# A change to a kernel

A Trainium2 kernel in Tile for eight cores. Each change is traced through the code before it is run; then its result is given, and at the end why.

## The inputs

From the reference program:

~~~python
kernel_name = 'mk_seq_preln_d1_jaxref_r8_d914cf'
_drawn_inputs = setup_float32
def setup_float32(seed: int=0):
    np.random.seed(seed)
    _w = jnp.asarray
    def _L0_attn_setup():
        import jax, jax.numpy as jnp
        import numpy as np
        N_HEADS = 16
        HEAD_DIM = 64
        DIM = 128
        BATCH = 2
        SEQ = 256
        key = jax.random.key(0)
        ks = jax.random.split(key, 6)
        hd = N_HEADS * HEAD_DIM
        scale_in = 1.0 / np.sqrt(DIM)
        scale_out = 1.0 / np.sqrt(hd)
        return {'x': jax.random.normal(ks[0], (BATCH, SEQ, DIM), dtype=jnp.float32), 'Wq': jax.random.normal(ks[1], (DIM, hd), dtype=jnp.float32) * scale_in, 'Wk': jax.random.normal(ks[2], (DIM, hd), dtype=jnp.float32) * scale_in, 'Wv': jax.random.normal(ks[3], (DIM, hd), dtype=jnp.float32) * scale_in, 'Wo': jax.random.normal(ks[4], (hd, DIM), dtype=jnp.float32) * scale_out, 'bo': jnp.zeros((DIM,), dtype=jnp.float32)}
    _L0_attn_in = _L0_attn_setup()
    def _L0_ffn_setup():
        import jax, jax.numpy as jnp
        import numpy as np
        NUM_EXPERTS = 160
        TOP_K = 8
        ROUTED_SCALE = 2.5
        HIDDEN = 128
        INTER = 64
        key = jax.random.key(0)
        ks = jax.random.split(key, 7)
        B, S = (1, 256)
        return {'hidden_states': jax.random.normal(ks[0], (B, S, HIDDEN), dtype=jnp.float32), 'router_w': jax.random.normal(ks[1], (NUM_EXPERTS, HIDDEN), dtype=jnp.float32) * 0.02, 'expert_bias': jnp.zeros((NUM_EXPERTS,), dtype=jnp.float32), 'w_gate': jax.random.normal(ks[2], (NUM_EXPERTS, INTER, HIDDEN), dtype=jnp.float32) * 0.02, 'w_down': jax.random.normal(ks[3], (NUM_EXPERTS, HIDDEN, INTER), dtype=jnp.float32) * 0.02, 'w_gate_shared': jax.random.normal(ks[4], (INTER, HIDDEN), dtype=jnp.float32) * 0.02, 'w_down_shared': jax.random.normal(ks[5], (HIDDEN, INTER), dtype=jnp.float32) * 0.02}
    _L0_ffn_in = _L0_ffn_setup()
    _d = {'L0_attn_x': _L0_attn_in['x'], 'L0_attn_Wq': _L0_attn_in['Wq'], 'L0_attn_Wk': _L0_attn_in['Wk'], 'L0_attn_Wv': _L0_attn_in['Wv'], 'L0_attn_Wo': _L0_attn_in['Wo'], 'L0_attn_bo': _L0_attn_in['bo'], 'L0_ffn_router_w': _L0_ffn_in['router_w'], 'L0_ffn_expert_bias': _L0_ffn_in['expert_bias'], 'L0_ffn_w_gate': _L0_ffn_in['w_gate'], 'L0_ffn_w_down': _L0_ffn_in['w_down'], 'L0_ffn_w_gate_shared': _L0_ffn_in['w_gate_shared'], 'L0_ffn_w_down_shared': _L0_ffn_in['w_down_shared']}
    _x0 = _d['L0_attn_x']
    _d['L0_attn_x'] = jax.random.normal(jax.random.fold_in(jax.random.key(0), 1), (16, 256, 128), dtype=_x0.dtype)
    del _x0
    return _d
def setup_float32(seed=0):
    import zlib
    import numpy as np
    out = dict(_drawn_inputs(seed))
    spreads = {'L0_attn_bo': (0.0, 0.1), 'L0_ffn_expert_bias': (0.0, 0.578)}
    factors = {'L0_ffn_router_w': 3.685,
     'L0_ffn_w_gate': 3.522,
     'L0_ffn_w_down': 3.508,
     'L0_ffn_w_gate_shared': 3.117,
     'L0_ffn_w_down_shared': 3.07}
    for name, (base, spread) in spreads.items():
        noise = np.random.default_rng([zlib.crc32(name.encode()), seed]).standard_normal(out[name].shape)
        drawn = base * np.exp(spread * noise) if base else spread * noise
        out[name] = jnp.asarray(drawn.astype(out[name].dtype))
    for name, factor in factors.items():
        out[name] = (out[name] * factor).astype(out[name].dtype)
    return out
def setup_inputs():
    return {k: jnp.asarray(v).astype(jnp.bfloat16) for k, v in setup_float32(0).items()}
~~~

## The kernel

This version passes the check below.

~~~python
import re
import concourse.bass as bass
from concourse import mybir
from concourse.masks import make_identity
BF = mybir.dt.bfloat16
F32 = mybir.dt.float32
ACTF = mybir.ActivationFunctionType
ALU = mybir.AluOpType
AX = mybir.AxisListType
ORDER = """
Ln1 xT0 Lo1 xTc0 k02 q03 k02e k00 Lm1 v01 q03e v11 k00e v01e wg1 v11e q01 wg1e q00 q01e k01 q00e v10 k01e wd0 k03 v10e wd0e A1 A5 k03e E1
xT1 wg0 xTc1 q02 wg0e E5 q13 k10 A7 k10e q13e sw A0 E7 swc q12 k13 q12e E0 v00 A3 k13e v21 q02e A4 v00e E3 k12 v21e wd1 B1 k12e A2 E4 B5
wd1e B0 Na1 Na5 B3 E2 Nb1 A10 Na0 Nb5 v31 Na3 Nb0 E10 B4 Nb3 A15 Na4 B2 Nb4 v31e q10 Na2 A6 E15 Nb2 q11 q10e T0 E6 q11e B10 k11 T0e A12 A11
k11e E12 B15 O0 Na10 Na15 Nb10 E11 v20 Nb15 A13 X0 v30 La0 E13 B7 B11 v30e A9 v20e A14 Na11 Na7 B6 Nb11 E9 Lb0 B13 Nb7 B12 Na13 E14 Na6 R0
Na12 A8 Nb13 Nb6 B9 E8 Rc0 Nb12 T1 Na9 Nb9 S10 L0 G0 Ss0 T1e B8 Lg0 G1 Na8 Ka0 O1 Th0 Nb8 Pb0 B14 gt0 X1 U0 S20 T2 Kb0 gs0 C0 U1 Sx0 G2 Na14
C0e U2 G3 FLa Nb14 U3 G4 La1 T3 T2e U4 G5 T3e O2 U5 Lb1 O3 M0 G6 X2 X3 R1 G7 La2 U6 D0 Rc1 M1 U7 FLb L1 S11 G8 FLc Lg1 D1 M2 Ss1 Th1 G9 U8
Ka1 D2 M3 Pb1 S21 G10 U9 Kb1 D3 Sx1 M4 U10 C1 G11 Lb2 C1e D4 M5 gt1 U11 G12 gs1 R2 D5 U12 M6 G13 Rc2 M7 D6 U13 S12 La3 G14 Ss2 L2 M8 D7 U14
G15 Lg2 M9 Th2 D8 Pb2 Lb3 U15 G16 Ka2 R3 D9 M10 U16 G17 Kb2 F0 D10 gt2 Rc3 U17 M11 G18 gs2 S13 C2 U18 D11 C2e M12 G19 Ss3 L3 G20 M13 U19 D12
Lg3 M14 U20 S23 S22 G21 Ka3 D13 Th3 U21 Sx3 D14 Sx2 M15 G22 gt3 Pb3 M16 G23 U22 D15 gs3 D16 U23 M17 G24 Kb3 D17 M18 U24 G25 M19 C3 D18 U25
M20 G26 C3e D19 M21 U26 G27 F1 M22 D20 U27 G28 M23 D21 U28 G29 M24 D22 U29 D23 M25 G30 M26 G31 U30 D24 D25 U31 M27 G32 M28 D26 U32 G33 M29
D27 U33 G34 M30 D28 U34 D29 M31 D30 F2 M32 G35 G36 M33 U35 D31 D32 U36 M34 G37 M35 D33 U37 G38 M36 D34 U38 G39 M37 D35 U39 D36 M38 D37 M39
D38 D39 F3
"""
ENG = dict(p.split(":") for p in """
q00e:A k00e:D q01e:D k01e:D q02e:A k02e:A q03e:A k03e:D v00e:D v01e:A v10e:D v11e:D q10e:D k10e:D q11e:D k11e:D q12e:D k12e:D q13e:A k13e:D
v20e:A v21e:D v30e:D v31e:A wg0e:D wd0e:A wg1e:A wd1e:D T0e:D C0e:D T1e:D C1e:D T2e:D C2e:D T3e:D C3e:A
""".split())
SHIFT = 40.0
MESH = ("core_a", "core_b", "hbm")
def input_shard_spec():
    return {
        "L0_attn_x": (MESH, None, None),
        "L0_ffn_w_gate": (MESH, None, None),
        "L0_ffn_w_down": (MESH, None, None),
    }
def kernel(tc, ins, outs):
    nc = tc.nc
    x_in = ins["L0_attn_x"]
    out = outs[0]
    NT, NB, H, D, E, NP = 4, 2, 16, 64, 160, 8
    groups = [list(range(8))]
    from contextlib import ExitStack
    ctx = ExitStack()
    with ctx:
        const = ctx.enter_context(tc.tile_pool(name="const", bufs=1))
        work = ctx.enter_context(tc.tile_pool(name="work", bufs=2))
        pexp = ctx.enter_context(tc.tile_pool(name="pexp", bufs=5))
        cbp = ctx.enter_context(tc.tile_pool(name="cbp", bufs=12))
        moe = ctx.enter_context(tc.tile_pool(name="moe", bufs=3))
        dram = ctx.enter_context(tc.tile_pool(name="dram", bufs=1, space=bass.MemoryType.DRAM))
        ps2 = ctx.enter_context(tc.tile_pool(name="ps2", bufs=2, space=bass.MemoryType.PSUM))
        ps1 = ctx.enter_context(tc.tile_pool(name="ps1", bufs=4, space=bass.MemoryType.PSUM))
        eps = const.tile([128, 1], F32, name="eps")
        sq = const.tile([128, 1], F32, name="sq")
        nc.vector.memset(eps[:], 1e-5)
        nc.scalar.activation(sq[:], eps[:], ACTF.Sqrt)
        x_sb = const.tile([128, NT, 128], BF, name="x_sb")
        nc.sync.dma_start(out=x_sb[:, 0:2, :].rearrange("p t d -> p (t d)"), in_=x_in[0, :, :].rearrange("(p t) d -> p (t d)", t=2))
        nc.scalar.dma_start(out=x_sb[:, 2:4, :], in_=x_in[1, :, :].rearrange("(t p) d -> p t d", t=2))
        wq = const.tile([128, 1024], BF, name="wq")
        wk = const.tile([128, 1024], BF, name="wk")
        wv = const.tile([128, 1024], BF, name="wv")
        nc.scalar.dma_start(out=wq[:], in_=ins["L0_attn_Wq"][:, :])
        nc.sync.dma_start(out=wk[:], in_=ins["L0_attn_Wk"][:, :])
        nc.scalar.dma_start(out=wv[:], in_=ins["L0_attn_Wv"][:, :])
        wg_n = const.tile([128, 10, 128], BF, name="wg_n")
        nc.sync.dma_start(out=wg_n[:], in_=ins["L0_ffn_w_gate"][:, :, :].rearrange("e i h -> (e i) h").rearrange("(p f) h -> p f h", f=10))
        wd_n = const.tile([128, 20, 64], BF, name="wd_n")
        nc.sync.dma_start(out=wd_n[:], in_=ins["L0_ffn_w_down"][:, :, :].rearrange("e h i -> h e i"))
        bo_b = const.tile([128, 128], BF, name="bo_b")
        nc.sync.dma_start(out=bo_b[:], in_=ins["L0_attn_bo"][:].partition_broadcast(128))
        rw_a = const.tile([128, 128], BF, name="rw_a")
        rw_b = const.tile([128, 128], BF, name="rw_b")
        nc.sync.dma_start(out=rw_a[:], in_=ins["L0_ffn_router_w"][0:128, :])
        nc.gpsimd.memset(rw_b[:], 0.0)
        nc.sync.dma_start(out=rw_b[0:32, :], in_=ins["L0_ffn_router_w"][128:160, :])
        wo = const.tile([128, 8, 128], BF, name="wo")
        nc.sync.dma_start(out=wo[:], in_=ins["L0_attn_Wo"][:, :].rearrange("(k p) d -> p k d", p=128))
        wgs = const.tile([128, 128], BF, name="wgs")
        wds = const.tile([128, 128], BF, name="wds")
        nc.gpsimd.memset(wgs[64:128, :], 0.0)
        nc.gpsimd.memset(wds[:, 64:128], 0.0)
        nc.sync.dma_start(out=wgs[0:64, :], in_=ins["L0_ffn_w_gate_shared"][:, :])
        nc.sync.dma_start(out=wds[:, 0:64], in_=ins["L0_ffn_w_down_shared"][:, :])
        eb_b = const.tile([128, E], BF, name="eb_b")
        nc.sync.dma_start(out=eb_b[:], in_=ins["L0_ffn_expert_bias"][:].partition_broadcast(128))
        ident = const.tile([128, 128], BF, name="ident")
        make_identity(nc, ident[:])
        mhalf = const.tile([128, NT], F32, name="mhalf")
        warm = const.tile([128, 512], BF, name="warm")
        va = [[const.tile([128, 8, 65], BF, name=f"va{t}{h}") for h in range(2)] for t in range(NT)]
        xn = const.tile([128, NT, 128], BF, name="xn")
        xnT = [const.tile([128, 256], BF, name=f"xnT{b}") for b in range(NB)]
        wmine = [const.tile([128, 10, 128], BF, name=f"wmine{h}") for h in range(2)]
        wallg = const.tile([128, 8, 1280], BF, name="wallg")
        walld = const.tile([128, 8, 1280], BF, name="walld")
        qT = [[const.tile([128, 2, 256], BF, name=f"qT{b}{h}") for h in range(4)] for b in range(NB)]
        kT = [[const.tile([128, 2, 256], BF, name=f"kT{b}{h}") for h in range(4)] for b in range(NB)]
        xb = [const.tile([128, 128], F32, name=f"xb{g}") for g in range(NT)]
        smallT = const.tile([128, 4, 128], BF, name="smallT")
        x1 = [const.tile([128, 128], F32, name=f"x1{g}") for g in range(NT)]
        gs = [const.tile([128, 1], F32, name=f"gs{g}") for g in range(NT)]
        x2T = [const.tile([128, 128], BF, name=f"x2T{g}") for g in range(NT)]
        rcs = const.tile([128, NT, H], F32, name="rcs")
        ob = [const.tile([128, 2, 128], BF, name=f"ob{b}") for b in range(NB)]
        oall = [const.tile([128, 8, 256], BF, name="oall0")] + [const.tile([64, 8, 2, 128], BF, name=f"oall{i}") for i in (1, 2)]
        cw0 = const.tile([128, 208], BF, name="cw0")
        nc.gpsimd.memset(cw0[:, 160:208], 0.0)
        cdr = [dram.tile([E, 128], BF, name=f"cdr{g}") for g in range(1, NT)]
        cbq = []
        ones = const.tile([128, 128], BF, name="ones")
        good = const.tile([128, 2], BF, name="good")
        goods = const.tile([128, 8, 2], BF, name="goods")
        flag = const.tile([1, 1], mybir.dt.int32, name="flag")
        DQ = [nc.sync]
        st = {}
        def ln_stats(src, n, root=False):
            stt = work.tile([128, n, 6], F32, name="ln_st", tag="ln_st")
            for i in range(n):
                nc.vector.bn_stats(out=stt[:, i, :], in_=src[:, i, :])
            return ln_rest(stt, n, root)
        def ln_rest(stt, n, root=False):
            mv = work.tile([128, n, 2], F32, name="ln_mv", tag="ln_mv")
            for i in range(n):
                nc.vector.bn_aggr(out=mv[:, i, :], in_=stt[:, i, :])
            if root:
                sd = work.tile([128, n], F32, name="ln_sd", tag="ln_sd")
                nc.scalar.activation(sd[:], mv[:, :, 1], ACTF.Sqrt, bias=eps[:])
                return mv, sd
            ve = work.tile([128, n], F32, name="ln_ve", tag="ln_ve")
            nc.vector.tensor_scalar_add(ve[:], mv[:, :, 1], 1e-5)
            rs = work.tile([128, n], F32, name="ln_rs", tag="ln_rs")
            nc.gpsimd.tensor_tensor(out=rs[:], in0=ve[:], in1=mhalf[:, 0:n], op=ALU.pow)
            return mv, rs
        def ln_apply(src, dst, n, mv, rs, eng=nc.vector):
            for i in range(n):
                eng.tensor_scalar(
                    out=dst[:, i, :],
                    in0=src[:, i, :],
                    scalar1=mv[:, i, 0:1],
                    scalar2=rs[:, i : i + 1],
                    op0=ALU.subtract,
                    op1=ALU.mult,
                )
        def evac(n, dst, src):
            if ENG[n] == "A":
                nc.scalar.copy(dst, src)
            else:
                nc.vector.tensor_copy(dst, src)
        def Ln(b):
            stt = st["ln1"] = work.tile([128, 2, 6], F32, name="ln_st", tag="ln_st")
            for i in range(2):
                nc.vector.bn_stats(out=stt[:, i, :], in_=x_sb[:, 2 + i, :])
        def Lo(b):
            st["ln1"] = ln_rest(st["ln1"], 2)
            for i in range(NT):
                nc.gpsimd.tensor_tensor(out=xb[i][:], in0=x_sb[:, i, :], in1=bo_b[:], op=ALU.add)
        def Lm(b):
            ln_apply(x_sb[:, 2:4, :], xn[:, 2:4, :], 2, *st.pop("ln1"))
        def xT(b):
            pt = st["xT", b] = ps1.tile([128, 256], BF, name="pt", tag="one")
            for i in range(2):
                nc.tensor.transpose(pt[:, i * 128 : (i + 1) * 128], xn[:, 2 * b + i, :], ident[:])
        def xTc(b):
            nc.vector.tensor_copy(xnT[b][:], st.pop(("xT", b))[:])
        def q(b, u, w=wq, key="q"):
            ps = st[key, b, u] = ps1.tile([128, 2, 256], F32, name="qk", tag="one")
            for j in range(2):
                p = 2 * u + j
                nc.tensor.matmul(ps[:, j, :], lhsT=w[:, p * 128 : (p + 1) * 128], rhs=xnT[b][:], start=True, stop=True)
        def k(b, u):
            q(b, u, wk, "k")
        def qe(b, u):
            evac(f"q{b}{u}e", qT[b][u][:], st.pop(("q", b, u))[:])
        def ke(b, u):
            evac(f"k{b}{u}e", kT[b][u][:], st.pop(("k", b, u))[:])
        def v(t, h):
            ps = st["v", t, h] = ps1.tile([128, 512], F32, name="vv", tag="one")
            tt = t % 2 * 128
            nc.tensor.matmul(ps[:], lhsT=xnT[t // 2][:, tt : tt + 128], rhs=wv[:, h * 512 : (h + 1) * 512], start=True, stop=True)
        def ve(t, h):
            evac(f"v{t}{h}e", va[t][h][:, :, 0:64], st.pop(("v", t, h))[:].rearrange("p (h d) -> p h d", d=64))
        def wg(h):
            pw = st["wg", h] = ps1.tile([128, 5, 128], BF, name="pw", tag="one")
            for i in range(5):
                nc.tensor.transpose(pw[:, i, :], wg_n[:, 5 * h + i, :], ident[:])
        def wd(h):
            pw = st["wd", h] = ps1.tile([128, 5, 128], BF, name="pw", tag="one")
            for i in range(5):
                t = 5 * h + i
                nc.tensor.transpose(pw[:, i, :], wd_n[:, 2 * t : 2 * t + 2, :].rearrange("p a i -> p (a i)"), ident[:])
        def wge(h):
            view = wmine[0][:].rearrange("p k f -> p (k f)").rearrange("p (q f) -> p f q", f=10)
            evac(f"wg{h}e", view[:, 5 * h : 5 * h + 5, :], st.pop(("wg", h))[:])
            gather("g")
        def wde(h):
            evac(f"wd{h}e", wmine[1][:, 5 * h : 5 * h + 5, :], st.pop(("wd", h))[:])
            gather("d")
        def gather(which):
            st["n", which] = st.get(("n", which), 0) + 1
            for i, (w, dst) in enumerate((("g", wallg), ("d", walld))):
                if st.get(("n", w)) == 2 and (w == "g" or st.get(("n", "g")) == 3):
                    st["n", w] = 3
                    with tc.collective(replica_groups=groups, shared_outs=[dst[:]], sems=1) as cc:
                        (recv,) = cc.sems
                        inc = cc.remote_dma_broadcast_einops(
                            dst[:], wmine[i][:].rearrange("p k f -> p (k f)"), remote_sem=recv, repeat="R p f -> S p R f"
                        )
                        cc.wait_inc(recv, inc, acquire=[dst[:]])
        def sw():
            pr = st["sw"] = ps1.tile([128, 4, 128], BF, name="pr", tag="one")
            for i, w in enumerate((rw_a, rw_b, wgs, wds)):
                nc.tensor.transpose(pr[:, i, :], w[:], ident[:])
        def swc():
            pr = st.pop("sw")
            nc.vector.tensor_copy(smallT[:], pr[:])
        def A(n):
            g, u = divmod(n, 4)
            b, it = divmod(g, 2)
            ps = st["A", n] = ps2.tile([128, 2, 512], F32, name="s_ji", tag="two")
            for pp in range(2):
                for jt in range(2):
                    for o in range(2):
                        r = slice(64 * o, 64 * o + 64)
                        c0 = (2 * pp + jt) * 128
                        nc.tensor.matmul(
                            ps[:, o, c0 : c0 + 128],
                            lhsT=kT[b][u][r, pp, jt * 128 : jt * 128 + 128],
                            rhs=qT[b][u][r, pp, it * 128 : it * 128 + 128],
                            start=True,
                            stop=True,
                        )
        def E_(n):
            e = st["E", n] = pexp.tile([128, 2, 512], BF, name="pT", tag="pT")
            nc.scalar.activation(e[:], st.pop(("A", n))[:], ACTF.Exp, scale=0.125, bias=-SHIFT)
        def B(n):
            g, u = divmod(n, 4)
            b, it = divmod(g, 2)
            e = st.pop(("E", n))
            po = st["B", n] = ps1.tile([128, 4, 65], F32, name="po", tag="one")
            for c in range(4):
                pp, o = divmod(c, 2)
                h = 4 * u + c
                for jt in range(2):
                    c0 = (2 * pp + jt) * 128
                    nc.tensor.matmul(
                        po[:, c, :],
                        lhsT=e[:, o, c0 : c0 + 128],
                        rhs=va[2 * b + jt][h // 8][:, h % 8, :],
                        start=(jt == 0),
                        stop=(jt == 1),
                    )
        def Na(n):
            g, u = divmod(n, 4)
            nc.vector.reciprocal(rcs[:, g, 4 * u : 4 * u + 4].unsqueeze(2), st["B", n][:, :, 64:65])
        def Nb(n):
            g, u = divmod(n, 4)
            if ("at", g) not in st:
                st["at", g] = work.tile([128, 1024], BF, name="a_sb", tag="a_sb", bufs=4)
            nc.vector.tensor_tensor(
                out=st["at", g][:, u * 256 : (u + 1) * 256].rearrange("p (c d) -> p c d", d=64),
                in0=st.pop(("B", n))[:, :, 0:64],
                in1=rcs[:, g, 4 * u : 4 * u + 4].unsqueeze(2).to_broadcast([128, 4, 64]),
                op=ALU.mult,
            )
        def T(g):
            pa = st["T", g] = ps1.tile([128, 8, 128], BF, name="pa", tag="one")
            at = st.pop(("at", g))
            for i in range(8):
                nc.tensor.transpose(pa[:, i, :], at[:, i * 128 : (i + 1) * 128], ident[:])
        def Te(g):
            st["aT", g] = work.tile([128, 8, 128], BF, name="aT", tag="aT")
            evac(f"T{g}e", st["aT", g][:], st.pop(("T", g))[:])
        def O(g):
            aT = st.pop(("aT", g))
            pw_ = st["O", g] = ps1.tile([128, 128], F32, name="pwo", tag="one")
            for i in range(8):
                nc.tensor.matmul(pw_[:], lhsT=aT[:, i, :], rhs=wo[:, i, :], start=(i == 0), stop=(i == 7))
        def X(g):
            nc.vector.tensor_tensor(out=x1[g][:], in0=st.pop(("O", g))[:], in1=xb[g][:], op=ALU.add)
        def La(g):
            st["ln", g] = ln_stats(x1[g][:].unsqueeze(1), 1)
        def Lb(g):
            x2 = st["x2", g] = work.tile([128, 1, 128], BF, name="x2", tag="x2")
            ln_apply(x1[g][:].unsqueeze(1), x2, 1, *st.pop(("ln", g)))
        def R(g):
            pt = st["R", g] = ps1.tile([128, 128], BF, name="pt2", tag="one")
            nc.tensor.transpose(pt[:], st.pop(("x2", g))[:, 0, :], ident[:])
        def Rc(g):
            nc.vector.tensor_copy(x2T[g][:], st.pop(("R", g))[:])
        def L(g):
            pl = st["L", g] = ps1.tile([128, E], F32, name="pl", tag="one")
            nc.tensor.matmul(pl[:], lhsT=x2T[g][:], rhs=smallT[:].rearrange("p a f -> p (a f)")[:, 0:E], start=True, stop=True)
        def Lg(g):
            lg = st["lg", g] = work.tile([128, E], F32, name="lg", tag="lg")
            nc.vector.tensor_tensor(out=lg[:], in0=st.pop(("L", g))[:], in1=eb_b[:], op=ALU.add)
        def Th(g):
            th = st["th", g] = work.tile([128, E], F32, name="th", tag="th")
            nc.scalar.activation(th[:], st["lg", g][:], ACTF.Tanh, scale=0.5)
        def Pb(g):
            pb = st["pb", g] = work.tile([128, E], F32, name="pb", tag="pb")
            nc.scalar.activation(pb[:], st.pop(("th", g))[:], ACTF.Copy, scale=0.5, bias=0.5)
        def Ka(g):
            lg = st["lg", g]
            t8 = st["t8", g] = work.tile([128, 8], F32, name="t8", tag="t8")
            nc.vector.max(out=t8[:], in_=lg[:])
            rep = st["rep", g] = work.tile([128, E], F32, name="rep", tag="rep")
            nc.vector.match_replace(out=rep[:], in_to_replace=t8[:], in_values=lg[:], imm_value=-3.0e38)
        def Kb(g):
            rep, pb = st.pop(("rep", g)), st.pop(("pb", g))
            cw = st["cw", g] = cw0 if g == 0 else work.tile([128, E], BF, name="cw", tag="cw")
            if g == 0:
                view = cw[:, 0:160].rearrange("p (k q a) -> p a q k", a=2, q=10)
            else:
                view = cw[:].rearrange("p (q a k) -> p a q k", a=2, q=10)
            for a in range(2):
                nc.vector.scalar_tensor_tensor(
                    out=view[:, a, :, :],
                    in0=rep[:].rearrange("p (q k a) -> p q k a", k=8, a=2)[:, :, :, a],
                    scalar=-2.9e38,
                    in1=pb[:].rearrange("p (q k a) -> p q k a", k=8, a=2)[:, :, :, a],
                    op0=ALU.is_lt,
                    op1=ALU.mult,
                )
        def gt(g):
            t = st["gt", g] = work.tile([128, 8], F32, name="gtt", tag="gtt")
            nc.scalar.activation(t[:], st["t8", g][:], ACTF.Tanh, scale=0.5)
        def gs_(g):
            t = st.pop(("gt", g))
            nc.vector.tensor_scalar(out=t[:], in0=t[:], scalar1=0.5, scalar2=0.5, op0=ALU.mult, op1=ALU.add)
            nc.vector.tensor_reduce(out=gs[g][:], in_=t[:], op=ALU.add, axis=AX.X)
            nc.vector.tensor_scalar(out=gs[g][:], in0=gs[g][:], scalar1=1e-9, scalar2=0.4, op0=ALU.add, op1=ALU.mult)
            nc.vector.reciprocal(gs[g][:], gs[g][:])
        def C(g):
            cw = st.pop(("cw", g))
            if g == 0:
                pc = st["C", g] = ps1.tile([68, 8, 128], BF, name="pc", tag="one")
                for i in range(8):
                    nc.tensor.transpose(pc[:, i, :], cw[:, 20 * i : 20 * i + 68], ident[:])
            else:
                pc = st["C", g] = ps1.tile([80, 2, 128], BF, name="pc", tag="one")
                for i in range(2):
                    nc.tensor.transpose(pc[:, i, :], cw[:, 80 * i : 80 * i + 80], ident[:])
        def Ce(g):
            pc = st.pop(("C", g))
            if g == 0:
                crow = work.tile([20, 8, 128], BF, name="crow", tag="crow", bufs=1)
                evac(f"C{g}e", crow[:], pc[0:20, :, :])
                st["crow", g] = crow[:].rearrange("(q a) k t -> q a (k t)", a=2)
            else:
                c80 = work.tile([80, 2, 128], BF, name="c80", tag="c80")
                evac(f"C{g}e", c80[:], pc[:])
                DQ[-1].dma_start(out=cdr[g - 1][:].rearrange("(h r) t -> r h t", h=2), in_=c80[:])
                st["crow", g] = cdr[g - 1][:].rearrange("(q a k) t -> q a (k t)", a=2, k=8)
            spread()
        def spread():
            while len(cbq) < 40 and ("crow", len(cbq) // 10) in st and len(cbq) - pos["m"] < 12:
                crow, qq = st["crow", len(cbq) // 10], len(cbq) % 10
                cbt = cbp.tile([128, 8, 128], BF, name="cbt", tag="cbt")
                src = crow[qq].unsqueeze(1).to_broadcast([2, 64, 1024])
                DQ[-1].dma_start(out=cbt[:].rearrange("p k t -> p (k t)"), in_=src)
                cbq.append(cbt)
        def S1(g):
            z = st["S1", g] = ps1.tile([128, 128], F32, name="zs", tag="one")
            nc.tensor.matmul(z[:], lhsT=smallT[:, 2, :], rhs=x2T[g][:], start=True, stop=True)
        def Ss(g):
            s = st["ss", g] = moe.tile([128, 128], BF, name="ss", tag="ss", bufs=2)
            nc.scalar.activation(s[:], st.pop(("S1", g))[:], ACTF.Silu)
        def S2(g):
            ph = st["S2", g] = ps1.tile([128, 128], F32, name="ph", tag="one")
            nc.tensor.matmul(ph[:], lhsT=st.pop(("ss", g))[:], rhs=smallT[:, 3, :], start=True, stop=True)
        def Sx(g):
            nc.vector.tensor_tensor(out=x1[g][:], in0=st.pop(("S2", g))[:], in1=x1[g][:], op=ALU.add)
        def G(i):
            g, c = divmod(i, 10)
            z = st["z", i] = ps2.tile([128, 8, 128], F32, name="z", tag="two")
            for j in range(8):
                r, kk = divmod(8 * c + j, 10)
                nc.tensor.matmul(z[:, j, :], lhsT=wallg[:, r, kk * 128 : (kk + 1) * 128], rhs=x2T[g][:], start=True, stop=True)
        def U(i):
            s = st["s", i] = moe.tile([128, 8, 128], BF, name="s", tag="s", bufs=12)
            nc.scalar.activation(s[:], st.pop(("z", i))[:], ACTF.Silu)
        def M(i):
            hw = st["hw", i] = moe.tile([128, 8, 128], BF, name="hw", tag="hw")
            nc.vector.tensor_tensor(out=hw[:], in0=st.pop(("s", i))[:], in1=cbq[i][:], op=ALU.mult)
            pos["m"] = i + 1
            spread()
        def D_(i):
            g, c = divmod(i, 10)
            if c == 0:
                st["acc", g] = ps1.tile([128, 128], F32, name="acc", tag="one")
            hw = st.pop(("hw", i))
            for j in range(8):
                r, kk = divmod(8 * c + j, 10)
                nc.tensor.matmul(
                    st["acc", g][:],
                    lhsT=hw[:, j, :],
                    rhs=walld[:, r, kk * 128 : (kk + 1) * 128],
                    start=(c == 0 and j == 0),
                    stop=(c == 9 and j == 7),
                )
        def F(g):
            b, it = divmod(g, 2)
            nc.vector.scalar_tensor_tensor(
                out=ob[b][:, it, :], in0=st.pop(("acc", g))[:], scalar=gs[g][:], in1=x1[g][:], op0=ALU.mult, op1=ALU.add
            )
            if g == 0:
                return
            if g == 1:
                src, dst, pat = ob[0][:].rearrange("p a f -> p (a f)"), oall[0], "R p f -> S p R f"
                to = out[:, :, :].rearrange("(r b) (p t) d -> b p r (t d)", b=2, t=2)[0]
            else:
                src, dst, pat = ob[1][:, it, :], oall[g - 1], "R (p t) f -> S p R t f"
                to = out[:, :, :].rearrange("(r b) (i p t) d -> b i p r (t d)", b=2, i=2, t=2)[1, it]
            frm = dst[:] if g == 1 else dst[:].rearrange("p r t f -> p r (t f)")
            with tc.collective(replica_groups=groups, shared_outs=[dst[:]], sems=1) as cc:
                (recv,) = cc.sems
                inc = cc.remote_dma_broadcast_einops(dst[:], src, remote_sem=recv, repeat=pat, **({} if g == 1 else {"sizes": {"t": 2}}))
                cc.wait_inc(recv, inc, acquire=[dst[:]])
            (DQ[-1] if g == 3 else nc.gpsimd).dma_start(out=to, in_=frm)
        def FLa():
            mm = work.tile([128, 2], F32, name="mm", tag="mm")
            flat = rcs[:].rearrange("p g h -> p (g h)")
            nc.vector.tensor_reduce(out=mm[:, 0:1], in_=flat, op=ALU.max, axis=AX.X)
            nc.vector.tensor_reduce(out=mm[:, 1:2], in_=flat, op=ALU.min, axis=AX.X)
            nc.vector.tensor_scalar(out=mm[:, 0:1], in0=mm[:, 0:1], scalar1=2.0**90, scalar2=None, op0=ALU.is_le)
            nc.vector.scalar_tensor_tensor(
                out=good[:, 0:1], in0=mm[:, 1:2], scalar=2.0**-100, in1=mm[:, 0:1], op0=ALU.is_ge, op1=ALU.mult
            )
            with tc.collective(replica_groups=groups, shared_outs=[goods[:]], sems=1) as cc:
                (recv,) = cc.sems
                inc = cc.remote_dma_broadcast_einops(goods[:], good[:], remote_sem=recv, repeat="R p f -> S p R f")
                cc.wait_inc(recv, inc, acquire=[goods[:]])
        def FLb():
            pf = st["FL"] = ps1.tile([128, 16], F32, name="pf", tag="one")
            nc.tensor.matmul(pf[:], lhsT=ones[:], rhs=goods[:].rearrange("p r f -> p (r f)"), start=True, stop=True)
        def FLc():
            cnt = work.tile([1, 1], F32, name="cnt", tag="cnt")
            nc.vector.tensor_reduce(out=cnt[:], in_=st.pop("FL")[0:1, :], op=ALU.add, axis=AX.X)
            nc.vector.tensor_scalar(out=flag[:], in0=cnt[:], scalar1=1023.5, scalar2=None, op0=ALU.is_lt)
        def safe_attention(g):
            b, it = divmod(g, 2)
            at = st["at", g] = work.tile([128, 1024], BF, name="a_sb", tag="a_sb", bufs=4)
            for p in range(8):
                ps = ps2.tile([128, 2, 512], F32, name="s_ij", tag="two")
                for o in range(2):
                    r = slice(64 * o, 64 * o + 64)
                    nc.tensor.matmul(
                        ps[:, o, 0:256],
                        lhsT=qT[b][p // 2][r, p % 2, it * 128 : it * 128 + 128],
                        rhs=kT[b][p // 2][r, p % 2, :],
                        start=True,
                        stop=True,
                    )
                mx = work.tile([128, 2], F32, name="mx", tag="mx")
                nc.vector.tensor_reduce(out=mx[:], in_=ps[:, :, 0:256], op=ALU.max, axis=AX.X)
                nc.vector.tensor_scalar_mul(mx[:], mx[:], -0.125)
                e = pexp.tile([128, 2, 512], BF, name="pT", tag="pT")
                for o in range(2):
                    nc.scalar.activation(e[:, o, 0:256], ps[:, o, 0:256], ACTF.Exp, scale=0.125, bias=mx[:, o : o + 1])
                pe = ps1.tile([128, 4, 128], BF, name="pe", tag="one")
                for o in range(2):
                    for jt in range(2):
                        nc.tensor.transpose(pe[:, 2 * o + jt, :], e[:, o, jt * 128 : jt * 128 + 128], ident[:])
                eT = pexp.tile([128, 2, 512], BF, name="pT", tag="pT")
                nc.vector.tensor_copy(eT[:, 0, :], pe[:].rearrange("p a t -> p (a t)"))
                po = ps1.tile([128, 2, 65], F32, name="po", tag="one")
                for o in range(2):
                    h = 2 * p + o
                    for jt in range(2):
                        c0 = (2 * o + jt) * 128
                        nc.tensor.matmul(
                            po[:, o, :],
                            lhsT=eT[:, 0, c0 : c0 + 128],
                            rhs=va[2 * b + jt][h // 8][:, h % 8, :],
                            start=(jt == 0),
                            stop=(jt == 1),
                        )
                rc = work.tile([128, 2, 1], F32, name="rc", tag="rc")
                nc.vector.reciprocal(rc[:], po[:, :, 64:65])
                nc.vector.tensor_tensor(
                    out=at[:, p * 128 : (p + 1) * 128].rearrange("p (c d) -> p c d", d=64),
                    in0=po[:, :, 0:64],
                    in1=rc[:].to_broadcast([128, 2, 64]),
                    op=ALU.mult,
                )
        def redo():
            for key in [kk for kk in st if isinstance(kk, tuple) and kk[0] == "crow"]:
                st.pop(key)
            cbq.clear()
            DQ.append(nc.gpsimd)
            pos["m"] = 0
            for g in range(NT):
                safe_attention(g)
                for name in "T Te O X La Lb R Rc L Lg Th Pb Ka Kb C Ce S1 Ss S2 Sx gt gs".split():
                    stage[name](g)
                for i in range(10 * g, 10 * g + 10):
                    for name in "GUMD":
                        stage[name](i)
                F(g)
        pos = {"m": 0}
        stage = {
            "xT": xT, "xTc": xTc, "q": q, "k": k, "v": v, "qe": qe, "ke": ke, "ve": ve, "wg": wg, "wd": wd, "wge": wge, "wde": wde,
            "sw": sw, "swc": swc, "A": A, "E": E_, "B": B, "Na": Na, "Nb": Nb, "T": T, "Te": Te, "O": O, "X": X, "La": La, "Lb": Lb, "R": R,
            "Rc": Rc, "L": L, "Lg": Lg, "Th": Th, "Pb": Pb, "Ka": Ka, "Kb": Kb, "gt": gt, "gs": gs_, "C": C, "Ce": Ce, "S1": S1,
            "Ss": Ss, "S2": S2, "Sx": Sx, "G": G, "U": U, "M": M, "D": D_, "F": F,
        }
        stage |= {"Ln": Ln, "Lo": Lo, "Lm": Lm, "FLa": FLa, "FLb": FLb, "FLc": FLc}
        def run(name):
            m = re.fullmatch(r"(S[12]|[A-Za-z]+)(\d*)(e?)", name)
            fn, num, tail = m.groups()
            args = [int(c) for c in num] if fn in ("q", "k", "v") else [int(num)] if num else []
            stage[fn + tail](*args)
        EN = mybir.EngineType
        with tc.manual_schedule(engines={EN.PE, EN.Activation, EN.DVE}):
            V, S = nc.vector.tensor_copy, nc.scalar.copy
            nc.vector.memset(mhalf[:], -0.5)
            nc.vector.memset(ones[:], 1.0)
            nc.vector.memset(good[:], 0.0)
            nc.vector.memset(warm[:], 0.0)
            for t in range(NT):
                for h in range(2):
                    nc.vector.memset(va[t][h][:, :, 64:65], 1.0)
            pwarm = ps2.tile([128, 2, 512], F32, name="pwarm", tag="two")
            for i in range(7):
                nc.tensor.matmul(pwarm[:, 0, :], lhsT=warm[:, 0:128], rhs=warm[:], start=True, stop=True)
            mv, sd = ln_stats(x_sb[:, 0:2, :], 2, root=True)
            nc.scalar.activation(sq[:], eps[:], ACTF.Exp)
            nc.vector.reciprocal(sd[:], sd[:])
            ln_apply(x_sb[:, 0:2, :], xn[:, 0:2, :], 2, mv, sd)
            for name in ORDER.split():
                run(name)
            bad = nc.values_load(flag[0:1, 0:1], min_val=0, max_val=1)
            with tc.If(bad > 0):
                redo()
~~~

## The check

Each version is built for the chip and then run in the instruction-level simulator with its race detector on. The run must end, and the outputs must be finite and agree with the reference within bounds. A version can fail by a data race, a semaphore race, a deadlock, NaN or inf, wrong values, a read of memory that it has not written, or a refusal by the build. The simulator fills memory that was never written with NaN and refuses most reads of bytes that still belong to an earlier tile. Tile gives a tile its slot at its first write; tiles of one tag take their slots in the order in which the code first writes them, while other ready work may be reordered; a deadlock over slots is found when the kernel is built. The race detector takes semaphore waits and drains, with what follows from them, as order. Queue order serves between TensorE's matmuls and transposes, except in the row-tile case below; on another engine it does not order a compute instruction's write after an earlier compute instruction's read, whatever the distance. It also counts as data races, when nothing orders them, two engines on one PSUM bank and 32-partition quadrant, reads included; two matmuls from different row tiles of one tiling mode into one bank and quadrant; and two Pool instructions in which different Q7 cores both read or both write the same 16 partitions, the cores being counted from each operand's start partition. A wait on an engine's compute instruction covers its earlier compute instructions. Most reads of SBUF or PSUM bytes last written under another tensor's name are refused, padding included.

## Change 1, to the kernel above

~~~diff
--- before.py
+++ after.py
@@ -8,22 +8,22 @@
 ALU = mybir.AluOpType
 AX = mybir.AxisListType
 ORDER = """
-Ln1 xT0 Lo1 xTc0 k02 q03 k02e k00 Lm1 v01 q03e v11 k00e v01e wg1 v11e q01 wg1e q00 q01e k01 q00e v10 k01e wd0 k03 v10e wd0e A1 A5 k03e E1
-xT1 wg0 xTc1 q02 wg0e E5 q13 k10 A7 k10e q13e sw A0 E7 swc q12 k13 q12e E0 v00 A3 k13e v21 q02e A4 v00e E3 k12 v21e wd1 B1 k12e A2 E4 B5
-wd1e B0 Na1 Na5 B3 E2 Nb1 A10 Na0 Nb5 v31 Na3 Nb0 E10 B4 Nb3 A15 Na4 B2 Nb4 v31e q10 Na2 A6 E15 Nb2 q11 q10e T0 E6 q11e B10 k11 T0e A12 A11
-k11e E12 B15 O0 Na10 Na15 Nb10 E11 v20 Nb15 A13 X0 v30 La0 E13 B7 B11 v30e A9 v20e A14 Na11 Na7 B6 Nb11 E9 Lb0 B13 Nb7 B12 Na13 E14 Na6 R0
-Na12 A8 Nb13 Nb6 B9 E8 Rc0 Nb12 T1 Na9 Nb9 S10 L0 G0 Ss0 T1e B8 Lg0 G1 Na8 Ka0 O1 Th0 Nb8 Pb0 B14 gt0 X1 U0 S20 T2 Kb0 gs0 C0 U1 Sx0 G2 Na14
-C0e U2 G3 FLa Nb14 U3 G4 La1 T3 T2e U4 G5 T3e O2 U5 Lb1 O3 M0 G6 X2 X3 R1 G7 La2 U6 D0 Rc1 M1 U7 FLb L1 S11 G8 FLc Lg1 D1 M2 Ss1 Th1 G9 U8
-Ka1 D2 M3 Pb1 S21 G10 U9 Kb1 D3 Sx1 M4 U10 C1 G11 Lb2 C1e D4 M5 gt1 U11 G12 gs1 R2 D5 U12 M6 G13 Rc2 M7 D6 U13 S12 La3 G14 Ss2 L2 M8 D7 U14
-G15 Lg2 M9 Th2 D8 Pb2 Lb3 U15 G16 Ka2 R3 D9 M10 U16 G17 Kb2 F0 D10 gt2 Rc3 U17 M11 G18 gs2 S13 C2 U18 D11 C2e M12 G19 Ss3 L3 G20 M13 U19 D12
-Lg3 M14 U20 S23 S22 G21 Ka3 D13 Th3 U21 Sx3 D14 Sx2 M15 G22 gt3 Pb3 M16 G23 U22 D15 gs3 D16 U23 M17 G24 Kb3 D17 M18 U24 G25 M19 C3 D18 U25
-M20 G26 C3e D19 M21 U26 G27 F1 M22 D20 U27 G28 M23 D21 U28 G29 M24 D22 U29 D23 M25 G30 M26 G31 U30 D24 D25 U31 M27 G32 M28 D26 U32 G33 M29
-D27 U33 G34 M30 D28 U34 D29 M31 D30 F2 M32 G35 G36 M33 U35 D31 D32 U36 M34 G37 M35 D33 U37 G38 M36 D34 U38 G39 M37 D35 U39 D36 M38 D37 M39
-D38 D39 F3
+Ln1 xT0 xTc0 Lo1 q01 q03 q01e k01 q03e k02 k01e k03 Lm1 q00 k03e k00 q00e A1 k00e A3 k02e xT1 E1 v11 xTc1 v10 v11e v01 v10e v00 A0 v01e E3
+q12 v00e q02 wg0 q12e q02e q13 E0 wg1 wg0e B3 A4 wg1e Na3 q13e A2 k11 E2 Nb3 wd1 k11e B1 wd0 E4 Na1 A6 wd1e B2 wd0e E6 q11 Nb1 B0 Na2 v20
+Nb2 A7 q11e Na0 v20e A5 E7 k13 Nb0 k10 k13e k12 E5 T0 k12e v31 A11 k10e T0e A14 E11 B4 v31e v21 q10 Na4 E14 Nb4 O0 q10e B5 A10 v21e X0 Na5
+A12 La0 E10 sw B7 Nb5 B6 Na7 E12 B11 swc A9 Lb0 Na11 Na6 Nb7 E9 A15 Nb11 R0 B10 Rc0 B14 E15 Nb6 L0 A8 Na10 Na14 Lg0 v30 Nb10 E8 T1 Ka0 A13
+T1e Th0 G0 Pb0 E13 Kb0 O1 v30e C0 U0 X1 Nb14 B12 C0e B9 B8 G1 Na12 Na9 Nb12 B13 Na8 Nb9 B15 U1 Nb8 G2 Na13 Na15 Nb13 T2 U2 Nb15 S10 G3 La1
+Ss0 T3 T2e U3 G4 Lb1 O2 T3e U4 R1 G5 Rc1 M0 L1 S11 G6 U5 X2 Lg1 D0 M1 U6 S20 G7 M2 O3 Th1 La2 U7 G8 Ka1 D1 Pb1 U8 X3 G9 Kb1 Lb2 D2 M3 U9 G10
+Sx0 M4 C1 D3 gt0 C1e La3 U10 G11 D4 M5 U11 G12 M6 D5 U12 Lb3 R2 M7 G13 D6 gs0 U13 R3 G14 M8 D7 FLa U14 G15 Rc3 Rc2 D8 M9 U15 L2 L3 G16 Lg2
+Lg3 Th2 D9 M10 Ss1 U16 G17 M11 D10 Pb2 Ka2 U17 S13 G18 Kb2 D11 gt2 M12 Th3 G19 U18 F0 C2 M13 D12 Pb3 C2e G20 M14 S21 S12 D13 U20 M15 D14 M16
+U19 D15 G21 M17 gt1 Ss2 D16 U21 M18 G22 M19 D17 Ss3 U22 G23 Ka3 D18 U23 Kb3 G24 M20 FLb C3 D19 U24 C3e G25 M21 gt3 D20 U25 M22 G26 D21 M23
+U26 G27 FLc Sx1 D22 M24 U27 G28 M25 D23 U28 gs2 G29 D24 M26 U29 G30 gs1 D25 U30 M27 G31 M28 D26 U31 G32 M29 D27 U32 D28 G33 G34 U33 M30 D29
+D30 M31 U34 G35 M32 D31 U35 G36 M33 D32 U36 M34 G37 F1 D33 M35 U37 G38 gs3 D34 U38 M36 G39 D35 M37 U39 D36 M38 S22 D37 M39 D38 Sx2 S23 D39
+Sx3 F2 F3
 """
 ENG = dict(p.split(":") for p in """
-q00e:A k00e:D q01e:D k01e:D q02e:A k02e:A q03e:A k03e:D v00e:D v01e:A v10e:D v11e:D q10e:D k10e:D q11e:D k11e:D q12e:D k12e:D q13e:A k13e:D
-v20e:A v21e:D v30e:D v31e:A wg0e:D wd0e:A wg1e:A wd1e:D T0e:D C0e:D T1e:D C1e:D T2e:D C2e:D T3e:D C3e:A
+q00e:D k00e:A q01e:A k01e:A q02e:D k02e:D q03e:D k03e:A v00e:D v01e:D v10e:A v11e:D q10e:D k10e:A q11e:A k11e:D q12e:A k12e:D q13e:D k13e:D
+v20e:D v21e:A v30e:D v31e:D wg0e:D wd0e:D wg1e:A wd1e:D T0e:D C0e:D T1e:D C1e:A T2e:D C2e:A T3e:D C3e:D
 """.split())
 SHIFT = 40.0
 MESH = ("core_a", "core_b", "hbm")
~~~

### Trace

1. The diff has two hunks.
   - Hunk one replaces the `ORDER` string. It touches every pool tag through program order: PSUM `one` (4 slots) and `two` (2 slots); SBUF `pT` (5), `s` (12), `hw` (3), `cbt` (12), `ss` (2), `a_sb` (4); and the two-slot `work` tags such as `t8`, `gtt`, `lg`, `th`, `pb`, `x2`.
   - Hunk two changes `ENG`, which moves some PSUM evacuations between ScalarE and VectorE. No shape, index or collective is altered.

2. Hunk two: are the moved evacuations legal? `evac` calls `nc.scalar.copy` or `nc.vector.tensor_copy`, PSUM to SBUF bf16, one input. The Trainium skill's PSUM page lets both engines read PSUM at any dtype. This closes on legality; all the names the new `ORDER` uses are keys of `ENG`.

3. Hunk one, data order: does each stage follow its producers?
   - `A1` needs `q01e k01e` and `A3` needs `q03e k03e`; all are earlier. `B3` needs `v01e v11e`, and `B1` needs `v00e v10e`; both hold. `B11` needs `v21e v31e`, and `B12` needs `v20e v30e`; both hold.
   - `T0` follows `Nb3 Nb1 Nb2 Nb0`, `T1` follows `Nb4 Nb5 Nb7 Nb6`, and `T2` and `T3` follow all of their four.
   - `FLa` comes after the sixteenth `Na` (`Na15` is before `T2`), so `rcs` is whole.
   - `M10` follows `C1e`, `M20` follows `C2e` and `M30` follows `C3e`.
   - `F1` follows `gs1` and `Sx1`; `F2` and `F3` follow `Sx2` and `Sx3`.

   No missing key and no unwritten read shows up.

4. Tag `one`, four slots: does any allocation find four live tiles in program order?
   - Early: at `v20` the live tiles are B2, q11, B0, v20, which is four, and `Nb2` then frees one. At `B11` they are sw, B7, B6, B11, again four, and `swc` frees one.
   - Middle: at `O3` they are S11, acc0, S20, O3; `X3` frees one. At `R3` they are S11, acc0, R2, R3. At `L3` they are S11, acc0, L2, L3.
   - Later: at `S12` they are acc1, S13, S21, S12. At `C3` they are acc1, S21, FL, C3, and `C3e` frees one. At `D20` they are acc1, S21, FL, acc2.
   - Last: after `FLc` and `Sx1` only acc1 and acc2 remain; `D30` adds acc3; `F1` leaves two, and `S22` and then `S23` fit.

   The count reaches four and never five, so this tag closes.

5. Tags `two` and `pT`.
   - `two`: `G33 G34` stand together after `U32`, so both slots are free at that point. Elsewhere each `A` or `G` has its second predecessor evacuated by an earlier `E` or `U`.
   - `pT`: at `E11` the live set is 4, 6, 7, 5, 11, which is five, and `B4` follows. At `E14` it is 6, 7, 5, 11, 14, and `B5` follows. At `E10` it is 6, 7, 11, 14, 10. At `E13` it is 12, 9, 15, 8, 13.

   Five is never exceeded.

6. Small tags: `ss` has two slots. `Ss2` and `Ss3` come after `S20` and `S21` have read tiles 0 and 1, so it closes. `t8`: `gt0` precedes `Ka2`, and `gt1` and `gt2` precede `Ka3`, so two slots suffice. `pb`: `Kb2` precedes `Pb3`. `lg`: `Ka0` and `Ka1` precede `Lg2` and `Lg3`.

7. Tag `gtt`: it is made by `work.tile([128, 8], F32, name="gtt", tag="gtt")` with no `bufs` override, so it has the two slots of `work` (`bufs=2`). ScalarE writes it first, in `gt`. VectorE reads it last, in `gs_`, at `tensor_reduce(out=gs[g][:], in_=t[:], ...)`. Does a third live tile occur? The order of these names in the new string is:
   - `gt0`, `gs0`: the first tile is taken and freed.
   - `gt2` (after `D11`), `gt1` (after `G21 M17`): both slots are taken.
   - `gt3` (after `G25 M21`): a third live tile is asked for.
   - `gs2` (after `D23 U28`), `gs1` (after `U29 G30`), `gs3` (after `G38`).

   So `gt3` can get a slot only after `gs2` or `gs1` has run. The old order paired each `gt` with its `gs` before the next `gt`, with at most one tile live.

8. Can VectorE reach `gs2` while ScalarE stands at `gt3`? The block opens `with tc.manual_schedule(engines={EN.PE, EN.Activation, EN.DVE})`, so on these three engines the stages stay in written order. The stretch reads `gt3 D20 U25 M22 G26 D21 M23 U26 G27 FLc Sx1 D22 M24 U27 G28 M25 D23 U28 gs2`.
   - VectorE before `gs2` runs `M22 M23 FLc Sx1 M24 M25`.
   - `M22`, `M23` and `M24` read `s` tiles from `U22`, `U23` and `U24`, all written on ScalarE before `gt3`, so those can go ahead.
   - `M25` reads `st.pop(("s", 25))`, written by `U25`, which is a ScalarE `Silu` placed after `gt3`.

   The cycle is: `gt3` waits for the slot freed by `gs2`; `gs2` stands behind `M25` on VectorE; `M25` waits for `U25`; `U25` stands behind `gt3` on ScalarE. The other candidate, `gs1`, is later still on VectorE and gives no way out.

9. Could the slot be freed otherwise? `gs_(2)` and `gs_(1)` hold the only readers of those two tiles, and tile 0 has already been reused: three tiles are live over two slots whatever the pairing. `tc.manual_schedule` lists Activation, so `U25` cannot overtake either. The suspicion stands.

10. Remaining places, briefly. `F2 F3` come back to back with separate `oall1` and `oall2` and one semaphore each. `cbt` is limited by `len(cbq) - pos["m"] < 12`. `redo` pairs its stages per `g`, with `gt gs` adjacent, so it adds no third `gtt` tile.

11. Weighing: data order, PSUM slots and the other tags close. The three live `gtt` tiles over two slots form a cycle between ScalarE and VectorE on every schedule that keeps the written order, and a slot deadlock is found when the kernel is built, before any value is computed. The forecast is a deadlock, centred on `gt3`.

Verdict before the run: it deadlocks (chance of passing: 3 in 100).

### Result

The version deadlocked.

~~~text
concourse.bass_interp.DeadlockException: Deadlock detected!
Tile gtt_1591 (needed by I-1592, InstActivation from kernel.py::327) is waiting for a slot of tag 'gtt' (without tag= or offset=, a tile's tag is its name) of pool 'work' (bufs=2); all of that tag's slots are held by gtt_1364, gtt_1478.
Tile z_1631 (needed by I-1632, InstMatmult from kernel.py::379) is waiting for a slot of tag 'two' of pool 'ps2' (bufs=2); all of that tag's slots are held by z_1578, z_1608.
Tile cbt_1669 (needed by I-1670, InstDMACopy from kernel.py::361) is waiting for a slot of tag 'cbt' (without tag= or offset=, a tile's tag is its name) of pool 'cbp' (bufs=12); all of that tag's slots are held by cbt_1410, cbt_1423, cbt_1441, cbt_1453, cbt_1476, cbt_1572, cbt_1574, cbt_1576, cbt_1589, cbt_1606, cbt_1627, cbt_1654.
If the tiles on a line above must be live at the same time, raise bufs= for their tag or give some of them another tag.
Core 0, ins I-1603, InstActivation from kernel.py::382 deadlocked waiting for instruction I-1592, InstActivation from kernel.py::327 to start in instruction I-1603
Core 0, ins I-1630, InstActivation from kernel.py::382 deadlocked waiting for instruction I-1603, InstActivation from kernel.py::382 to start in instruction I-1630
Core 0, ins I-1633, InstMatmult from kernel.py::379 deadlocked waiting for instruction I-1632, InstMatmult from kernel.py::379 to start in instruction I-1633
Core 0, ins I-1634, InstMatmult from kernel.py::379 deadlocked waiting for instruction I-1633, InstMatmult from kernel.py::379 to start in instruction I-1634
Core 0, ins I-1636, InstMatmult from kernel.py::379 deadlocked waiting for instruction I-1635, InstMatmult from /opt
~~~

## Trying a fix

Steps 7 and 8 found it. gtt_1591 is gt3's tile; gtt_1364 and gtt_1478, the holders, are gt2's and gt1's. I-1603, the Silu at line 382, is U25 waiting behind I-1592. A third slot suffices and keeps the new ORDER intact.

~~~diff
--- before.py
+++ after.py
@@ -324,5 +324,5 @@
                 )
         def gt(g):
-            t = st["gt", g] = work.tile([128, 8], F32, name="gtt", tag="gtt")
+            t = st["gt", g] = work.tile([128, 8], F32, name="gtt", tag="gtt", bufs=3)
             nc.scalar.activation(t[:], st["t8", g][:], ACTF.Tanh, scale=0.5)
         def gs_(g):
~~~

At most gt2, gt1 and gt3 are live together, so gt3 starts without gs2 and U25 then feeds M25. The new slot costs 32 bytes per partition against several KiB left by a count of the pools. Recounts give at most four live in one, two in two, five in pT, three in hw and two in t8, with frees written before each next need. A race hidden by the deadlock is the remaining, small risk. Chance of passing: 92 in 100.

The patched version passed the check.

The run confirms that a third `gtt` slot lets the changed order build and that no second fault shows in the check; the patched version was not run on a chip. The patch cures the fault. The order of change 1 stays whole, with no wait added, and the price is 32 bytes per partition. The code shows no other tag to mend. The space estimate is borne out only as far as the build accepted it.

## Why change 1 failed

`tc.manual_schedule` lists PE, Activation and DVE, and so keeps `gt` in its written place on ScalarE and `gs_` in its written place on VectorE. Before the change, each `gs` stood before the next `gt` in `ORDER`, and two slots were enough.

On a chip. The build stops while the instructions are being ordered, so no program exists and nothing reaches a chip.

The trace in hindsight. The forecast was right, and the deciding steps 7 and 8 hold.

The recounts hold too: `one` peaks at four, for instance with S11, acc0, L2 and L3; `pT` peaks at five; `gs2` does come after `M25`. The pass of the patched version bears out that `one`, `pT`, `ss` and the other tags have enough slots. The trace did not name the waits on `two` and `cbt` that the cycle drags along; both went away with the `gtt` wait, so neither was a fault of its own.

To carry over. When a hand-written stage order changes under a manual schedule, count for each tag the tiles live between first write and last access, read or write, against its `bufs`, small tags included. Where the count exceeds the slots, check whether the freeing stage stands behind work that itself waits on the blocked engine.
